# A change to a kernel

A Trainium2 kernel in Tile. Each change is traced through the code before it is run; then its result is given, and at the end why.

## The inputs

The reference program's inputs, by name, type and shape:

~~~text
x: float32 [4, 256, 64, 64]
L0_conv_smooth_w: float32 [256, 256, 3, 3]
L0_conv_smooth_b: float32 [256]
L0_conv_gn1_w: float32 [256]
L0_conv_gn1_b: float32 [256]
L0_conv_g_w: float32 [128, 256]
L0_conv_g_b: float32 [128]
L0_conv_theta_w: float32 [128, 256]
L0_conv_theta_b: float32 [128]
L0_conv_phi_w: float32 [128, 256]
L0_conv_phi_b: float32 [128]
L0_conv_w_w: float32 [256, 128]
L0_conv_w_b: float32 [256]
L0_conv_gn2_w: float32 [256]
L0_conv_gn2_b: float32 [256]
L1_conv_g_norm: float32 [1, 256, 1, 1]
L1_conv_w_qkv: float32 [384, 256]
L1_conv_w_out: float32 [256, 128]
L1_conv_b_out: float32 [256]
L1_conv_g_out: float32 [1, 256, 1, 1]
L2_conv_Wd1: float32 [8, 256]
L2_conv_bd1: float32 [8]
L2_conv_Wd2: float32 [2304, 8]
L2_conv_bd2: float32 [2304]
L2_conv_Wp1: float32 [8, 256]
L2_conv_bp1: float32 [8]
L2_conv_Wp2: float32 [65536, 8]
L2_conv_bp2: float32 [65536]
L2_conv_bias: float32 [256]
L3_conv_experts: float32 [4, 256, 256, 1, 1]
L3_conv_w1: float32 [64, 256]
L3_conv_w2: float32 [4, 64]
~~~

## The kernel

This version passes the check below. Parts that the changes do not touch are left out, as marked.

~~~python
from contextlib import ExitStack
import concourse.bass as bass
import concourse.tile as tile
from concourse import mybir
from concourse.masks import make_identity
from concourse._compat import with_exitstack
F32 = mybir.dt.float32
AF = mybir.ActivationFunctionType
ALU = mybir.AluOpType
AX = mybir.AxisListType
P = 128
NH = 2
HW = 64
N = HW * HW
CH = 1024
RB = 8
HEADS, HD = 4, 32
HID = HEADS * HD
# ... lines 19 to 31 left out
class Chain:
    def __init__(self, layers, rate=1.0, held=()):
        self.layers, self.rate, self.due = layers(self), rate, []
        self.held, self.unsettled = held, []
    def fill(self, n):
        for _ in range(min(n, len(self.held))):
            self.unsettled.append(self.held.pop(0)())
# ... lines 39 to 42 left out
    def later(self, n, f):
        self.due.append((n, f))
# ... lines 45 to 51 left out
            if k <= 0:
                f()
    def steps(self):
        credit = 0.0
        for part in (self.layers, self.pending()):
            for n in part:
                credit += n * self.rate
                while credit >= 1:
                    credit -= 1
                    yield
                    self.tick()
@with_exitstack
def conv_preact_fast(ctx: ExitStack, tc: tile.TileContext, guard, x, wc, wtpg, ww, wqkv, wout, w1cat, wd2,
                     bd2, wp2, bp2, experts, rw1, rw2, vec, btp, bg, bo, b1cat, out):
    nc = tc.nc
    B = x.shape[0]
    cp = ctx.enter_context(tc.tile_pool(name="const", bufs=1))
# ... lines 69 to 76 stand in the diff
    def filter_tile(name):
        return wk.tile([P, NH, NH * P], F32, tag="u", name=name, bufs=3)
    def junk():
        return wk.tile([P, 512], F32, tag="junk", name="junk")
    def bank(name):
        return pp.tile([P, 512], F32, tag="bank", name=name, bufs=8)
    def tt(o, a, b, op):
        nc.vector.tensor_tensor(o, a, b, op)
    def stt(o, a, s, b, op0, op1):
        nc.vector.scalar_tensor_tensor(o, a, s, b, op0, op1)
    def add_by_dma(o, i):
        nc.gpsimd.dma_start(out=o, in_=i, accum_op=ALU.add)
    xp = cp.tile([P, NH, HW + 2, HW], F32, name="xp")
    big_all = cp.tile([P, NH, (HW + 2) * RW], F32, name="big")
    big = big_all[:, :, 0:N]
    tpg = cp.tile([P, 3, N], F32, name="tpg")
    ra = cp.tile([P, NH, IY, RW], F32, name="ra")
# ... lines 94 to 121 left out
    wqkv_s = resident("wqkv_s", wqkv)
# ... lines 123 to 138 left out
    ident = cp.tile([P, P], F32, name="ident")
    make_identity(nc, ident)
    ones = cp.tile([P, P], F32, name="ones")
    nc.gpsimd.memset(ones, 1.0)
    half = cp.tile([P, 8], F32, name="half")
    nc.gpsimd.memset(half, -0.5)
    def block_average(name, k):
        member = sp.tile([P, P // k], F32, name=name + "_m", bufs=1)
        nc.vector.tensor_reduce(member, ident.rearrange("p (g k) -> p g k", k=k), AX.X, ALU.add)
        t = cp.tile([P, P], F32, name=name)
        nc.vector.tensor_scalar(t.rearrange("p (g k) -> p g k", k=k),
                                member.unsqueeze(2).to_broadcast([P, P // k, k]), 1.0 / k, None, ALU.mult)
        return t
    same = cp.tile([HT * HP, 2 * R], F32, name="same")
    tt(same, ident[0:HT * HP, 0:2 * R], ident[0:HT * HP, HP:HP + 2 * R], ALU.add)
    for t in range(2, HT):
        tt(same, same, ident[0:HT * HP, t * HP:t * HP + 2 * R], ALU.add)
    avg32 = block_average("avg32", HD)
    avg8 = block_average("avg8", 8)
    def rsqrt(o, v):
        nc.gpsimd.tensor_tensor(o, v, half[:, 0:v.shape[1]], ALU.pow)
    gains = cp.tile([P, 2, NH], F32, name="gains")
    def scale_weights(w):
        nc.vector.tensor_scalar(bo_s, bo_s, 1.0 / HEADS, None, ALU.mult)
        nc.vector.tensor_scalar(gains, vec_s[:, V_GN:V_GN + 2, :], float(NH * P) ** 0.5, None, ALU.mult)
        for h in range(NH):
            nc.vector.tensor_scalar(wqkv_s[:, h, :], wqkv_s[:, h, :], gains[:, 0, h:h + 1], None, ALU.mult)
        yield 1.5
        ps = bank("ps_wn")
        for h in range(NH):
            sq = k2("wsq")
            nc.scalar.activation(sq[:, 0:2 * HID], wqkv_s[:, h, 0:2 * HID], AF.Square)
            yield 1
            nc.tensor.matmul(ps[:, 0:2 * HID], ones, sq[:, 0:2 * HID], start=(h == 0), stop=(h == NH - 1))
        wmax = sp.tile([P, 1], F32, name="wmax", bufs=1)
        nc.vector.tensor_reduce(wmax, ps[:, 0:2 * HID], AX.X, ALU.max)
# ... lines 175 to 183 left out
    rc = big.rearrange("p h (i n) -> p h i n", n=MY * HW)[:, :, :, 2 * HW:3 * HW + 2]
    def filter_down(rows):
        for h in range(NH):
# ... lines 187 to 189 left out
            elif rows == (5,):
                nc.scalar.copy(u1[:, 5, h], w[2])
            elif rows == (1, 2):
                ends, mid = k4("ends")[:, 0:3 * NH * P], k4("mid")[:, 0:3 * NH * P]
                nc.scalar.mul(mid, w[1], 1 / 6)
                tt(ends, w[0], w[2], ALU.add)
                stt(u1[:, 1, h], ends, -1 / 6, mid, ALU.mult, ALU.subtract)
                stt(u1[:, 2, h], ends, -1 / 6, mid, ALU.mult, ALU.add)
            else:
                far, mid = k4("far")[:, 0:3 * NH * P], k4("mid2")[:, 0:3 * NH * P]
                nc.scalar.mul(far, w[2], 1 / 6)
                nc.scalar.mul(mid, w[1], 1 / 12)
                stt(far, w[0], 1 / 24, far, ALU.mult, ALU.add)
# ... lines 203 to 207 left out
    def filter_across(a):
        ends = u1[:, a].rearrange("p h (j o) -> p h j o", j=3)
        s, mid = (t.rearrange("p (h o) -> p h o", h=NH)
                  for t in (wk.tile([P, 512], F32, tag="inv", name="ends2"), k2("middle") if a == 4 else junk()))
        if a == 2:
            t = k4("both_u").rearrange("p (b h o) -> p b h o", b=2, h=NH)
            both = [t[:, b] for b in range(2)]
        else:
            both = [k2("both_u").rearrange("p (h o) -> p h o", h=NH) if a == 4 else filter_tile("both_u") for _ in range(2)]
        nc.scalar.mul(mid, ends[:, :, 1], 0.5)
        tt(s, ends[:, :, 0], ends[:, :, 2], ALU.add)
        stt(both[0], s, 0.5, mid, ALU.mult, ALU.add)
        stt(both[1], s, 0.5, mid, ALU.mult, ALU.subtract)
# ... lines 221 to 223 left out
    def filters_across(w):
# ... lines 225 to 231 left out
        for a in range(TY):
            t = loaded[a]
            f = big[:, a % 2, n:n + (TX - 2) * NH * NH * P].rearrange("p (k h o) -> p k h o", k=TX - 2, h=NH)
            first, mid, last = (t[:, :, j, :] for j in range(3))
# ... lines 236 to 245 left out
        return sp.tile([P, NH, 8, 6], F32, name="st")
# ... lines 247 to 275 left out
        rstd = sp.tile([P, NH], F32, name="rstd")
# ... lines 277 to 281 left out
    def norm_bias(gm, rstd, shift):
        nb = sp.tile([P, NH], F32, name="nb")
# ... lines 284 to 297 left out
    def negated(gm, rstd):
        nb = sp.tile([P, NH], F32, name="nb")
# ... lines 300 to 311 left out
        mul, add, sub = ALU.mult, ALU.add, ALU.subtract
# ... lines 313 to 327 left out
    def across_plain(k, rows):
# ... lines 329 to 331 left out
        first, second, op = ((0, 2, ALU.subtract), (1, 2, ALU.add), (2, 1, ALU.subtract), (1, 3, ALU.subtract))[k]
# ... lines 333 to 338 left out
        mul, add, sub = ALU.mult, ALU.add, ALU.subtract
# ... lines 340 to 366 left out
    def joiner(st, factor=None):
# ... lines 368 to 405 left out
        def row_products(a, rows):
            banks = []
# ... lines 408 to 427 left out
    def planar_joiner(st):
# ... lines 429 to 433 left out
        def products(pair, v, u):
            banks = []
# ... lines 436 to 477 left out
    def normalise_planar(gm, rstd):
        nb = negated(gm, rstd)
# ... lines 480 to 492 left out
    def normalise(gm, rstd):
        nb = negated(gm, rstd)
        for q in range(4):
# ... lines 496 to 498 left out
            nc.scalar.activation(xin[:, 1, rows, :], xin[:, 1, rows, :], AF.Identity,
                                 bias=nb[:, 1:2], scale=rstd[:, 1:2])
# ... lines 501 to 504 left out
    def normed_relu(w, b, st):
        bias = vec_s[:, V_SB, :]
        _, gm, rstd = yield from group_finish(st, avg32, 1e-5, bias)
        sc, sh = affine(gm, rstd, vec_s[:, V_G1W, :], vec_s[:, V_G1B, :], bias, 1.0)
        if b == 1:
            for s in range(2):
                tiles = bass.ts(s, IY // 2)
                for h in range(NH):
                    for k in range(MY):
                        nc.scalar.activation(
                            image[:, h, tiles, k, :].rearrange("p i (t j) -> p i j t", j=MX),
                            outs[:, h, k].rearrange("p j (i t) -> p i j t", t=IX)[:, tiles], AF.Relu,
                            bias=sh[:, h:h + 1], scale=sc[:, h:h + 1])
# ... lines 518 to 528 left out
        _, gm, rstd = yield from input_stats()
# ... lines 530 to 582 left out
        _, gm, rstd = yield from input_stats()
# ... lines 584 to 641 left out
    def convolve_first(w):
# ... lines 643 to 648 left out
        _, gm, rstd = yield from input_stats()
# ... lines 650 to 669 left out
        for row, rows in ((3, rc), (4, rb)):
            this = across_all(row, rows)
# ... lines 672 to 692 left out
        for oh in range(NH):
# ... lines 694 to 697 left out
            for k in (1, 2):
                for i, f in enumerate((AF.Identity, AF.Square)):
                    nc.scalar.activation(k4("about").rearrange("p (y x) -> p y x", x=HW), image[:, oh, :, k, :], f,
                                         bias=minus[:, oh:oh + 1], accum_out=sums[:, i, oh, k - 1:k])
        for i, (y, ps) in enumerate(y3):
# ... lines 703 to 706 left out
        def moments():
            mv = sp.tile([P, NH, 2], F32, name="mv")
            both = sp.tile([P, 2, NH], F32, name="both_m", bufs=1)
            sq = sp.tile([P, NH], F32, name="sq_m", bufs=1)
# ... lines 711 to 750 left out
    def residual_known():
        nc.vector.tensor_scalar(factors[:, 0, :], vec_s[:, V_G2W, :], 0.1, None, ALU.mult)
        nc.vector.tensor_scalar(factors[:, 1, :], vec_s[:, V_G2B, :], 0.1, None, ALU.mult)
        res_mv.append(sp.tile([P, NH, 2], F32, name="rmv", bufs=1))
# ... lines 755 to 757 left out
    def attend(b):
        probs, todo = {}, []
        st = wy_stats[b] = sp.tile([P, NH, 8, 6], F32, name="wy_st")
        def multiply(q, h, wt, xc):
            nc.vector.scalar_tensor_tensor(xc[:, h, :], wt[:, h, :], pivot_in[:, h:h + 1], xc[:, h, :], ALU.add, ALU.mult,
                                           accum_out=joint[:, h, q:q + 1])
# ... lines 764 to 796 left out
        def ended_by_dram(q, py, tot):
            at = b * NQ + q
            inv = wk.tile([P, 512], F32, tag="inv", name="inv")
            nc.vector.scalar_tensor_tensor(inv, tot[:, 0:512], 1.0, tot[:, 512:CH], ALU.mult, ALU.add,
                                           accum_out=guard[:, 0, at:at + 1])
# ... lines 802 to 831 left out
        def ended(q, py, tot, xc):
            at = b * NQ + q
            inv = wk.tile([P, 512], F32, tag="inv", name="inv")
            nc.vector.scalar_tensor_tensor(inv, tot[:, 0:512], 1.0, tot[:, 512:CH], ALU.mult, ALU.add,
                                           accum_out=guard[:, 0, at:at + 1])
            yield
            pss = bank("pss")
            nc.tensor.matmul(pss, ones, inv, start=True, stop=True)
            wt = k4("wt").rearrange("p (h n) -> p h n", h=NH)
            if at == B * NQ - 1:
                yt = k2("yt")
                nc.scalar.copy(yt, py)
                banks = [bank("ps_wy") for _ in range(NH)]
                for h in range(NH):
                    nc.tensor.matmul(banks[h], ww_s[:, bass.ts(h, P)], yt, start=True, stop=True)
                yield
                nc.vector.reciprocal(inv, pss)
                for h in range(NH):
                    tt(wt[:, h, :], banks[h], inv, ALU.mult)
                nc.scalar.activation(junk(), inv, AF.Copy, accum_out=guard[:, 1, at:at + 1])
                yield
            else:
                yield
                nc.vector.reciprocal(inv, pss)
                yt = k2("yt")
                tt(yt, py, inv, ALU.mult)
                yield
                nc.scalar.activation(junk(), inv, AF.Copy, accum_out=guard[:, 1, at:at + 1])
                for h in range(NH):
                    ps = bank("ps_wy")
                    nc.tensor.matmul(ps, ww_s[:, bass.ts(h, P)], yt, start=True, stop=True)
                    nc.scalar.copy(wt[:, h, :], ps)
# ... lines 864 to 867 left out
        for i in range(NQ * NM):
            q, m = divmod(i, NM)
            if m == 0:
                py = bank("py")
                tot = k4("tot")
# ... lines 873 to 894 left out
    def nonlocal_out(w, b, big, k4, xs_in):
        PARTS = [(c, h) for c in range(N // CH) for h in range(NH)]
        def load_parts(i):
            c, h = PARTS[i]
            wy = (k4 if xs_in is None else pool4)("wy")
            nc.sync.dma_start(out=wy, in_=wy_d[b, h, :, bass.ts(c, CH)])
            if xs_in is not None:
                return wy, xs_in[:, h, bass.ts(c, CH)]
            xs = k4("xs")
            nc.sync.dma_start(out=xs, in_=xs_d[b, h, :, bass.ts(c, CH)])
            return wy, xs
        parts = [load_parts(i) for i in range(2 if xs_in is None else 4)]
        bias = vec_s[:, V_WB, :]
        st, between = stats_tile(), ()
        if xs_in is not None:
            yield 1
            between = last_block
        wmv, gm, rstd = yield from group_finish(wy_stats[b], avg32, 1e-5, bias, between)
        def added(i, sc):
            c, h = PARTS[i]
            wy, xs = parts[i]
            stt(big[:, h, bass.ts(c, CH)], wy, sc[:, h:h + 1], xs, ALU.mult, ALU.add)
        if xs_in is not None:
# ... lines 918 to 925 left out
            tt(off, off, bias, ALU.subtract)
            nc.vector.tensor_reduce(cov, joint, AX.X, ALU.add)
            tt(off, off, rmv[:, :, 0], ALU.mult)
            stt(cov, cov, 1.0 / N, off, ALU.mult, ALU.subtract)
# ... lines 930 to 934 left out
            def variance():
                tt(var, wmv[:, :, 1], sc, ALU.mult)
                stt(var, cov, 2.0, var, ALU.mult, ALU.add)
# ... lines 938 to 940 left out
            def shift():
                tt(sh, bias, gm, ALU.subtract)
                tt(sh, sh, sc, ALU.mult)
                tt(sh, sh, factors[:, 1, :], ALU.add)
            def on_the_way():
                for s in range(2):
                    for h in range(NH):
                        cols = bass.ts(s, 512)
                        wy, xs = parts[h]
                        stt(big[:, h, cols], wy[:, cols], sc[:, h:h + 1], xs[:, cols], ALU.mult, ALU.add)
# ... lines 951 to 961 left out
        sc, sh = affine(gm, rstd, vec_s[:, V_G2W, :], vec_s[:, V_G2B, :], bias, 0.1)
        w.fill(2)
        for i, (c, h) in enumerate(PARTS):
            added(i, sc)
            if i + 2 < len(PARTS):
                parts.append(load_parts(i + 2))
            yield 0.6
            for s in range(2):
                nc.vector.bn_stats(st[:, h, 2 * c + s, :], big[:, h, bass.ts(2 * c + s, 512)])
            yield 0.6
        w.settle()
        return st, sh, None
    def linear_attention(w, b, big, qT, k4, st, sh, sums):
        alone = sums is not None
        if alone:
            sh, shift = sh
            def at_last():
                next(sums)
                shift()
            _, gm, rstd = yield from group_finish(st, avg8, 1e-5, None, (lambda: next(sums), at_last))
        else:
            _, gm, rstd = yield from group_finish(st, avg8, 1e-5, sh)
        nb = norm_bias(gm, rstd, sh)
        pctx = bank("ps_ctx")
        NC = N // 512
# ... lines 987 to 1046 stand in the diff
            if c + 1 < NC:
                ahead = normed(c + 1)
# ... lines 1049 to 1072 stand in the diff
        w2 = k2("w2")[:, 0:NH * P]
        stt(w2, pw[:, 0:NH * P], HD * float(HD) ** -0.5, bo_s, ALU.mult, ALU.add)
        w.settle()
        yield 1
        st = stats_tile()
        def outputs(c):
            zr = sp.tile([P, 4], F32, name="zr", bufs=3)
            banks = []
            for s in range(2):
                ps = bank("ps_o").rearrange("p (j o) -> p j o", j=2)
                for j in range(2):
                    nc.tensor.matmul(ps[:, j, :], qT[:, bass.ts(4 * c + 2 * s + j, P)], w2, start=True, stop=True)
                for j in range(2):
                    nc.scalar.activation(junk()[:, 0:NH * P], ps[:, j, :], AF.Square, accum_out=zr[:, 2 * s + j:2 * s + j + 1])
                banks.append(ps)
            return zr, banks
        def root(zr):
            nc.vector.tensor_scalar(zr, zr, 1e-24, None, ALU.max)
            rsqrt(zr, zr)
        def scaled(zr, banks):
            z = k4("z").rearrange("p (j o) -> p j o", j=4)
            if alone:
                for j in range(4):
                    src = banks[j // 2][:, j % 2, :]
                    if j < 3:
                        nc.scalar.activation(z[:, j, :], src, AF.Copy, scale=zr[:, j:j + 1])
# ... lines 1099 to 1101 left out
            for s in range(2):
                tt(z[:, bass.ts(s, 2), :], banks[s], zr[:, bass.ts(s, 2)].unsqueeze(2).to_broadcast([P, 2, NH * P]), ALU.mult)
            return z
        def added(c, z, halves=range(NH)):
            cols = bass.ts(c, 512)
            for h in halves:
                pt = bank("ps_zt")
                for j in range(4):
                    nc.tensor.transpose(pt[:, bass.ts(j, P)], z[:, j, bass.ts(h, P)], ident)
                stt(big[:, h, cols], pt, gains[:, 1, h:h + 1], big[:, h, cols], ALU.mult, ALU.add)
                nc.vector.bn_stats(st[:, h, c, :], big[:, h, cols])
        if alone:
            this, last = outputs(0), None
            root(this[0])
            for c in range(NC):
                after = outputs(c + 1) if c + 1 < NC else None
                if after is not None:
                    root(after[0])
                z = scaled(*this)
                if last is not None:
                    added(c - 1, last)
                this, last = after, z
# ... lines 1124 to 1127 left out
            added(NC - 1, last)
# ... lines 1129 to 1131 left out
        for c in range(NC):
# ... lines 1133 to 1135 left out
            if last is not None:
# ... lines 1137 to 1143 left out
        added(NC - 1, last)
        return st
    TAPS = [(i, j) for i in range(3) for j in range(3) if (i, j) != (1, 1)]
    def generated(w, b, big, k4, st, sh, diag):
        mv, gm, rstd = yield from group_finish(st, avg8, 1e-5, sh)
        pivot = sp.tile([P, NH], F32, name="pivot", bufs=1)
        tt(pivot, sh, mv[:, :, 0], ALU.subtract)
        nb = norm_bias(gm, rstd, sh)
# ... lines 1152 to 1154 left out
        tt(w1n, w1_s, rstd.unsqueeze(2).to_broadcast([P, NH, HP]), ALU.mult)
# ... lines 1156 to 1164 left out
        pk = k2("pk")
# ... lines 1166 to 1170 left out
        def hidden(g):
            blocks = list(range(g * HT, min((g + 1) * HT, N // 512)))
            ps = bank("ps_h")
            for h in range(NH):
                for t, c in enumerate(blocks):
                    nc.tensor.matmul(ps[bass.ts(t, HP), :], w1n[:, h, :], big[:, h, bass.ts(c, 512)],
                                     start=(h == 0), stop=(h == NH - 1))
            rows = slice(0, len(blocks) * HP)
            nc.scalar.activation(junk()[rows, :], ps[rows, :], AF.Relu, bias=b1n[rows, :], accum_out=hs[rows, g:g + 1])
        for c in range(N // 512):
# ... lines 1181 to 1183 left out
            normed = xin[:, h, bass.ts(q, CH // HW), :], big[:, h, bass.ts(q, CH)].rearrange("p (y x) -> p y x", x=HW)
            if diag is not None and (h == 1 or q > 1):
                nc.vector.tensor_scalar(*normed, rstd[:, h:h + 1], nb[:, h:h + 1], ALU.mult, ALU.add)
            else:
                nc.scalar.activation(*normed, AF.Identity, bias=nb[:, h:h + 1], scale=rstd[:, h:h + 1])
# ... lines 1189 to 1198 left out
        nc.tensor.matmul(ppl[:, 0:2 * R], ones[0:HT * HP, :], pd, start=True, stop=True)
# ... lines 1200 to 1202 left out
        dkp = k2("dkp")[:, 0:NH * 9 * R].rearrange("p (k r) -> p k r", r=R)
        tt(dkp, wd2_s, pb[:, 0:R].unsqueeze(1).to_broadcast([P, NH * 9, R]), ALU.mult)
# ... lines 1205 to 1207 left out
        if diag is None:
# ... lines 1209 to 1241 left out
        def pointwise_added(c, res):
            cols = bass.ts(c, 512)
            for oh in range(NH):
# ... lines 1245 to 1247 left out
                else:
                    nc.vector.scalar_tensor_tensor(big[:, oh, cols], res[oh], 1.0, big[:, oh, cols], ALU.mult, ALU.add,
                                                   accum_out=sums[:, 0, oh, c:c + 1])
                    nc.scalar.activation(junk(), big[:, oh, cols], AF.Square, bias=pivot[:, oh:oh + 1],
                                         accum_out=sums[:, 1, oh, c:c + 1])
        def taps(i, some=TAPS, over=slice(0, CH // HW)):
# ... lines 1254 to 1283 left out
        def in_order(mine):
            dw[mine[0]] = centre(mine[0])
            slices = [load_wp2(0), load_wp2(1)]
            for n, i in enumerate(mine):
# ... lines 1288 to 1298 left out
                if h == NH - 1:
                    d = [dw[2 * c + h] for h in range(NH)]
                    for s in range(2):
                        w.later(1 + s, lambda c=c, s=s, d=d: pointwise(c, s, d))
            yield 2
            yield from w.pending()
        def shared_out():
            slices = [load_wp2(j) for j in range(R // 2)]
            yield from w.pending()
            products = taps_by_products([(1, TAPS[:6]), (3, TAPS), (5, TAPS)])
            dw[0] = centre(0)
            for k in range(9):
                nc.scalar.activation(diag[:, k, :], ident, AF.Copy, scale=dk[:, 9 + k:10 + k])
# ... lines 1312 to 1350 left out
            banks = [[bank("ps_pw") for _ in range(NH)] for _ in range(2)]
            def half(s, h):
                for oh in range(NH):
                    nc.tensor.matmul(banks[s][oh], pk[:, h * NH * P + oh * P:h * NH * P + (oh + 1) * P],
# ... lines 1355 to 1363 left out
            for s in range(2):
                pointwise_added(6 + s, banks[s])
        if diag is None:
            yield from in_order(range(len(PARTS)))
        else:
            yield from shared_out()
# ... lines 1370 to 1372 left out
    def mixed(w, b, big, k4, st, sh, held):
        ex = []
        for j in range(NE // 2):
            ex.append(pool4("ex").rearrange("p (k o) -> p k o", k=2))
            nc.sync.dma_start(out=ex[j], in_=experts[:, bass.ts(j, 2), :])
        mv, gm, rstd = yield from group_finish(st, avg8, 1e-5, sh)
# ... lines 1379 to 1389 left out
        hb = k2("hb")[0:EH, 0:P]
        nc.vector.tensor_scalar(hb, ones[0:EH, :], hid, None, ALU.mult)
# ... lines 1392 to 1398 left out
        nc.scalar.activation(al, pl[:, 0:NE], AF.Exp, bias=nm, accum_out=asum)
        nc.vector.reciprocal(asum, asum)
# ... lines 1401 to 1405 left out
        mix = k2("wm").rearrange("p (h o) -> p h o", h=NH)
        wm = []
        for h in range(NH):
            wm.append(mix[:, h, :] if held is None else filter_tile("wmh")[:, 0, :])
            for j in range(NE):
# ... lines 1411 to 1413 left out
                else:
                    stt(wm[h], e, scales[:, h, j:j + 1], wm[h], ALU.mult, ALU.add)
# ... lines 1416 to 1419 left out
        def bias():
# ... lines 1421 to 1426 left out
        def multiply(ps, c, oh, h):
            nc.tensor.matmul(ps, wm[h][:, bass.ts(oh, P)], big[:, h, bass.ts(c, 512)], start=(h == 0), stop=(h == NH - 1))
        def adder(ps, c, oh):
            def added():
                res, cols = k2("res"), bass.ts(c, 512)
                stt(res, ps, b3[:, oh:oh + 1], big[:, oh, cols], ALU.add, ALU.add)
                return lambda: nc.sync.dma_start(out=out[b, bass.ts(oh, P), cols], in_=res)
            return added
        def product(c, oh):
            ps = bank("ps_ex")
            for h in range(NH):
                multiply(ps, c, oh, h)
            return adder(ps, c, oh)
        pieces = [(c, oh) for c in range(N // 512) for oh in range(NH)]
        if held is not None:
            bias()
            for c, oh in pieces:
                held.append(lambda c=c, oh=oh: lambda added=product(c, oh): added()())
            return
        w.settle()
        first = [bank("ps_ex") for _ in range(4)]
        for h in range(NH):
            for ps, (c, oh) in zip(first, pieces):
# ... lines 1450 to 1461 stand in the diff
            st = yield from linear_attention(w, b, big, qT, k4, st, sh, sums)
            st, sh = yield from generated(w, b, big, k4, st, sh if sums is None else sh[0], diag)
            if b + 2 < B:
                load_x(b + 2)
            elif b + 2 == B:
                for h in range(NH):
                    for q in range(2):
                        half_image = bass.ts(q, N // 2)
                        nc.sync.dma_start(out=x_cols[:, h, half_image], in_=xs_d[b + 1, h, :, half_image])
            yield from mixed(w, b, big, k4, st, sh, held)
        return layers
    def both(*parts):
        def layers(w):
            for part in parts:
                yield from part(w)
        return layers
# ... lines 1478 to 1481 left out
    def in_turns(spare, pool):
        count = iter(range(1 << 20))
        def take(name):
            i = next(count)
# ... lines 1486 to 1488 left out
    with tc.manual_schedule(engines={E.PE, E.Activation, E.DVE, E.Pool, E.SP}):
        run(Chain(convolve_first).steps())
        run(project())
        for b in range(B - 1):
            attention = attend(b)
            parts = [tail(b - 1, big, qT), lambda w: convolve(w, b + 1)] if b > 0 else [
# ... lines 1495 to 1501 left out
        held = []
# ... lines 1503 to 1505 left out
        run(Chain(tail(B - 2, big, qT, held=held), 1.24).steps(), attention)
        end = Chain(tail(B - 1, tpg[:, 0:NH, :], tpg[:, NH, :], in_turns(spare, k4), diag, x_cols), held=held)
# ... lines 1508 to 1511 left out
        for part, _ in enumerate(attention):
# ... lines 1513 to 1517 left out
def conv_preact_general(ctx: ExitStack, tc: tile.TileContext, x, wc, wtpg, ww, wqkv, wout, w1cat, wd2,
                       bd2, wp2, bp2, experts, rw1, rw2, vec, btp, bg, bo, b1cat, out):
    nc = tc.nc
    B = x.shape[0]
    cp = ctx.enter_context(tc.tile_pool(name="const", bufs=1))
    slots = ctx.enter_context(tc.tile_pool(name="slots", bufs=9))
    tp = ctx.enter_context(tc.tile_pool(name="trans", bufs=2))
    sp = ctx.enter_context(tc.tile_pool(name="small", bufs=3))
# ... lines 1526 to 1529 left out
        return slots.tile([P, N], F32, tag="slot", name=name)
    def wide(name):
        return psf.tile([P, CH], F32, tag="wide", name=name)
    def bank(name):
        return pst.tile([P, 512], F32, tag="bank", name=name)
    def acc(name):
        return psa.tile([P, 512], F32, tag="acc", name=name)
    def load_x(b):
        halves = []
        for h in range(NH):
# ... lines 1540 to 1543 left out
            halves.append(t)
# ... lines 1545 to 1555 left out
    wqkv_s = resident("wqkv_s", wqkv)
# ... lines 1557 to 1568 left out
    ident = cp.tile([P, P], F32, name="ident")
    make_identity(nc, ident)
    ones = cp.tile([P, P], F32, name="ones")
    nc.gpsimd.memset(ones, 1.0)
    def block_diagonal(name, k):
        member = cp.tile([P, P // k], F32, name=name + "_m")
        nc.vector.tensor_reduce(member, ident.rearrange("p (g k) -> p g k", k=k), AX.X, ALU.add)
        t = cp.tile([P, P], F32, name=name)
        nc.vector.tensor_copy(t.rearrange("p (g k) -> p g k", k=k),
                              member.unsqueeze(2).to_broadcast([P, P // k, k]))
        return t
    mask32 = block_diagonal("mask32", HD)
    avg32 = cp.tile([P, P], F32, name="avg32")
    nc.vector.tensor_scalar(avg32, mask32, 1.0 / 32, None, ALU.mult)
# ... lines 1583 to 1586 left out
    for h in range(NH):
        nc.vector.tensor_scalar(wqkv_s[:, h, :], wqkv_s[:, h, :], gains[:, 0, h:h + 1], None, ALU.mult)
# ... lines 1589 to 1605 left out
        rstd = sp.tile([P, NH], F32, name="rstd")
# ... lines 1607 to 1637 left out
    def attention(b, theta, phi, g):
        NJ = N // CH
        for grp in range(N // 256):
            pT = [slot(f"pT_{b}_{grp}_{k}").rearrange("p (m n) -> p m n", n=256) for k in range(2)]
            for half in range(2):
# ... lines 1643 to 1646 left out
                for j in range(NJ):
# ... lines 1648 to 1652 left out
                    nc.scalar.activation(pr[:, bass.ts(j, CH)], ps, AF.Exp, bias=nm[:, j:j + 1],
                                         accum_out=es[:, j:j + 1])
# ... lines 1655 to 1663 left out
                for j in range(NJ):
                    cols = bass.ts(j, CH)
                    nc.vector.tensor_scalar(pr[:, cols], pr[:, cols], w[:, j:j + 1], None, ALU.mult)
                    for s in range(2):
                        q = 2 * j + s
                        pt = bank("ps_pt")
# ... lines 1670 to 1682 left out
    def layer0(b, r):
        _, gm, rstd = group_stats(r, avg8, 1e-5)
        xn = normalised(r, gm, rstd, f"xn0_{b}")
        xs = []
        for oh in range(NH):
# ... lines 1688 to 1702 left out
        _, gm, rstd = group_stats(xs, avg32, 1e-5)
        sc, sh = affine(gm, rstd, vec_s[:, V_G1W, :], vec_s[:, V_G1B, :], 1.0)
        for c in range(N // CH):
            for h in range(NH):
                cols = bass.ts(c, CH)
                nc.scalar.activation(xs[h][:, cols], xs[h][:, cols], AF.Relu,
                                     bias=sh[:, h:h + 1], scale=sc[:, h:h + 1])
# ... lines 1710 to 1735 left out
        for oh in range(NH):
# ... lines 1737 to 1744 left out
        _, gm, rstd = group_stats(wy, avg32, 1e-5)
        sc, sh = affine(gm, rstd, vec_s[:, V_G2W, :], vec_s[:, V_G2B, :], 0.1)
        for h in range(NH):
            for c in range(N // CH):
                cols = bass.ts(c, CH)
                nc.scalar.activation(wy[h][:, cols], wy[h][:, cols], AF.Identity,
                                     bias=sh[:, h:h + 1], scale=sc[:, h:h + 1])
                nc.vector.tensor_tensor(r[h][:, cols], r[h][:, cols], wy[h][:, cols], ALU.add)
    def layer1(b, r):
        NB = N // P
        _, gm, rstd = group_stats(r, avg8, 1e-5)
        xg = normalised(r, gm, rstd, f"xg_{b}")
        pss = acc("ps_ss")
        for c in range(N // 512):
            sq = tp.tile([P, NH, 512], F32, tag="t4k", name="sq")
# ... lines 1760 to 1765 left out
        rinv = sp.tile([P, NB], F32, name="rinv")
# ... lines 1767 to 1770 left out
        for j2 in range(NB // 2):
# ... lines 1772 to 1780 left out
            for s in range(2):
                j = 2 * j2 + s
                nc.scalar.activation(v[:, bass.ts(j, HID)], ps[:, s, bass.ts(2, HID)], AF.Copy,
                                     scale=rinv[:, j:j + 1])
        qT = slot(f"qT_{b}")
        G = 8
        for c in range(NB // G):
# ... lines 1788 to 1797 left out
            for s in range(2):
                pt = bank("ps_qt")
# ... lines 1800 to 1819 left out
        pctx = acc("ps_ctx")
        for j in range(NB):
            nc.tensor.matmul(pctx[:, 0:P], v[:, bass.ts(j, P)], k[:, bass.ts(j, P)],
                             start=(j == 0), stop=(j == NB - 1))
        pks = acc("ps_ks")
        for j in range(NB):
            nc.tensor.matmul(pks[:, 0:1], k[:, bass.ts(j, P)], ones[:, 0:1], start=(j == 0), stop=(j == NB - 1))
        cm = sp.tile([P, P], F32, name="cm", bufs=1)
        nc.vector.tensor_tensor(cm, pctx[:, 0:P], mask32, ALU.mult)
        rk = sp.tile([P, 1], F32, name="rk")
        nc.vector.reciprocal(rk, pks[:, 0:1])
        pw = acc("ps_w2")
        nc.tensor.matmul(pw[:, 0:NH * P], cm, wout_s, start=True, stop=True)
        w2 = sp.tile([P, NH * P], F32, name="w2", bufs=1)
        nc.vector.tensor_scalar(w2, pw[:, 0:NH * P], rk, float(HD) ** -0.5, ALU.mult, ALU.mult)
        for c in range(NB // 4):
# ... lines 1836 to 1839 left out
            nc.vector.tensor_tensor(z, ps, bo_s.unsqueeze(1).to_broadcast([P, 4, NH * P]), ALU.add)
            zr = sp.tile([P, 4], F32, name="zr")
            for j in range(4):
                junk = tp.tile([P, NH * P], F32, tag="junk", name="junk")
                nc.scalar.activation(junk, z[:, j, :], AF.Square, accum_out=zr[:, j:j + 1])
            nc.vector.tensor_scalar(zr, zr, 1e-24, None, ALU.max)
            nc.scalar.activation(zr, zr, AF.Sqrt)
            nc.vector.reciprocal(zr, zr)
            nc.vector.tensor_tensor(z, z, zr.unsqueeze(2).to_broadcast([P, 4, NH * P]), ALU.mult)
            for h in range(NH):
                pt = bank("ps_zt")
                for j in range(4):
                    nc.tensor.transpose(pt[:, bass.ts(j, P)], z[:, j, bass.ts(h, P)], ident)
                cols = bass.ts(c, 512)
                nc.vector.scalar_tensor_tensor(r[h][:, cols], pt, gains[:, 1, h:h + 1], r[h][:, cols],
                                               ALU.mult, ALU.add)
    def layer2(b, r):
        wp2_s = slot(f"wp2_{b}").rearrange("p (r o) -> p r o", r=R)
        nc.sync.dma_start(out=wp2_s, in_=wp2)
        _, gm, rstd = group_stats(r, avg8, 1e-5)
        xn = normalised(r, gm, rstd, f"xn2_{b}")
        hs = sp.tile([2 * R, 8], F32, name="hs")
        for c in range(8):
# ... lines 1863 to 1866 left out
            junk = tp.tile([P, 512], F32, tag="junk2", name="junk2")
            nc.scalar.activation(junk[0:2 * R, :], ps[0:2 * R, :], AF.Relu, bias=b1_s, accum_out=hs[:, c:c + 1])
# ... lines 1869 to 1872 left out
        nc.vector.tensor_scalar(pd, ident[0:2 * R, 0:2 * R], pooled, None, ALU.mult)
        pp = acc("ps_pool")
        nc.tensor.matmul(pp[:, 0:2 * R], ones[0:2 * R, :], pd, start=True, stop=True)
# ... lines 1876 to 1878 left out
        nc.vector.tensor_tensor(dkp, wd2_s, pb[:, 0:R].unsqueeze(1).to_broadcast([P, NH * 9, R]), ALU.mult)
# ... lines 1880 to 1912 left out
    def layer3(b, r):
        ex = slot(f"ex_{b}")[:, 0:NE * NH * NH * P].rearrange("p (k o) -> p k o", k=NE)
        nc.sync.dma_start(out=ex, in_=experts)
        mv, gm, rstd = group_stats(r, avg8, 1e-5)
# ... lines 1917 to 1925 left out
        nc.vector.tensor_scalar(hb, ones[0:EH, :], hid, None, ALU.mult)
# ... lines 1927 to 1932 left out
        nc.scalar.activation(al, pl[:, 0:NE], AF.Exp, bias=nm, accum_out=asum)
        nc.vector.reciprocal(asum, asum)
# ... lines 1935 to 1940 left out
        xg = normalised(r, gm, rstd, f"xn3_{b}")
        for c in range(N // CH):
            for oh in range(NH):
                ps = wide("ps_ex")
                for s in range(2):
                    for h in range(NH):
                        nc.tensor.matmul(ps[:, bass.ts(s, 512)], wm[:, h, bass.ts(oh, P)],
                                         xg[h][:, bass.ts(2 * c + s, 512)], start=(h == 0), stop=(h == NH - 1))
                cols = bass.ts(c, CH)
                nc.vector.tensor_tensor(r[oh][:, cols], ps, r[oh][:, cols], ALU.add)
                nc.gpsimd.dma_start(out=out[b, bass.ts(oh, P), cols], in_=r[oh][:, cols])
    for b in range(B):
        layer0(b, r)
        layer1(b, r)
        layer2(b, r)
        ahead = load_x(b + 1) if b + 1 < B else None
        layer3(b, r)
        r = ahead
@with_exitstack
def conv_preact_kernel(ctx: ExitStack, tc: tile.TileContext, *args):
    nc = tc.nc
    B = args[0].shape[0]
    gp = ctx.enter_context(tc.tile_pool(name="guard", bufs=1))
    guard = gp.tile([P, 2, B * NQ + 1], F32, name="guard")
    conv_preact_fast(tc, guard, *args)
    fit = gp.tile([P, 2, B * NQ + 1], F32, name="fit")
    for side in range(2):
# ... lines 1968 to 1978 stand in the diff
    with tc.If(in_range < 1):
        conv_preact_general(tc, *args)
def _laid_out(i):
    import numpy as np
    def halves(v):
        return v.reshape(NH, P).T
    C = NH * P
    b = i["x"].shape[0]
    tpg = np.stack([i["L0_conv_theta_w"], i["L0_conv_phi_w"], i["L0_conv_g_w"]])
    vec = np.stack([halves(np.asarray(i[k]).reshape(C)) for k in (
        "L0_conv_smooth_b", "L0_conv_gn1_w", "L0_conv_gn1_b", "L0_conv_w_b", "L0_conv_gn2_w", "L0_conv_gn2_b",
        "L1_conv_g_norm", "L1_conv_g_out", "L2_conv_bias")], axis=1)
    return {
        "x": i["x"].reshape(b, C, N),
        "wc": i["L0_conv_smooth_w"].reshape(C, NH, P, 9).transpose(2, 1, 3, 0),
        "wtpg": tpg.reshape(3, P, NH, P).transpose(3, 2, 0, 1),
        "ww": i["L0_conv_w_w"].T,
        "wqkv": i["L1_conv_w_qkv"].reshape(3 * HID, NH, P).transpose(2, 1, 0),
# ... lines 1997 to 2011 left out
def kernel(**inputs):
# ... lines 2013 to 2015 left out
    from concourse import mybir as _mybir
    from concourse.bass_utils import run_bass_kernel_spmd as _run
    nc = _bacc.Bacc("TRN2", target_bir_lowering=False, num_devices=1)
    arrays, args = {}, []
    for name, a in _laid_out({k: _np.asarray(v) for k, v in inputs.items()}).items():
        a = _np.ascontiguousarray(a)
        arrays[f"in_{name}_dram"] = a
        args.append(nc.dram_tensor(f"in_{name}_dram", a.shape, _mybir.dt.from_np(a.dtype), kind="ExternalInput").ap())
    shape = inputs["x"].shape
    args.append(nc.dram_tensor("out_0_dram", (shape[0], NH * P, N), _mybir.dt.float32, kind="ExternalOutput").ap())
# ... lines 2026 to 2029 left out
~~~

## The check

Each version is built for the chip and then run in the instruction-level simulator with its race detector on. The run must end, and the outputs must be finite and agree with the reference within bounds. A version can fail by a data race, a semaphore race, a deadlock, NaN or inf, wrong values, a read of memory that it has not written, or a refusal by the build. The simulator fills memory that was never written with NaN and refuses most reads of bytes that still belong to an earlier tile. Tile gives a tile its slot at its first write; tiles of one tag take their slots in the order in which the code first writes them, while other ready work may be reordered; a deadlock over slots is found when the kernel is built.

## Change 1, to the kernel above

~~~diff
--- before.py
+++ after.py
@@ -69,8 +69,10 @@
     wk = ctx.enter_context(tc.tile_pool(name="work", bufs=1))
     sp = ctx.enter_context(tc.tile_pool(name="small", bufs=2))
     pp = ctx.enter_context(tc.tile_pool(name="ps", bufs=1, space=bass.MemoryType.PSUM))
+    def k4_wide(name):
+        return wk.tile([P, CH + 4], F32, tag="k4", name=name, bufs=9)
     def k4(name):
-        return wk.tile([P, CH], F32, tag="k4", name=name, bufs=9)
+        return k4_wide(name)[:, 0:CH]
     pool4 = k4
     def k2(name):
         return wk.tile([P, 512], F32, tag="k2", name=name, bufs=4)
@@ -987,60 +989,65 @@
         def normed(c):
             cols = bass.ts(c, 512)
             xg = k4("xg").rearrange("p (h n) -> p h n", h=NH)
+            nc.scalar.activation(xg[:, 0, :], big[:, 0, cols], AF.Identity, bias=nb[:, 0:1], scale=rstd[:, 0:1])
+            nc.vector.tensor_scalar(xg[:, 1, :], big[:, 1, cols], rstd[:, 1:2], nb[:, 1:2], ALU.mult, ALU.add)
+            return xg
+        def turned(xg):
+            rinv = sp.tile([P, 4], F32, name="rinv", bufs=4)
+            banks = []
+            for s in range(2):
+                ps = bank("ps_xt").rearrange("p (j c) -> p j c", j=2)
+                for j in range(2):
+                    for h in range(NH):
+                        nc.tensor.transpose(ps[:, j, bass.ts(h, P)], xg[:, h, bass.ts(2 * s + j, P)], ident)
+                for j in range(2):
+                    nc.scalar.activation(junk()[:, 0:NH * P], ps[:, j, :], AF.Square, accum_out=rinv[:, 2 * s + j:2 * s + j + 1])
+                banks.append(ps)
+            nc.vector.tensor_scalar(rinv, rinv, 1e-24, None, ALU.max)
+            rsqrt(rinv, rinv)
+            return rinv, banks
+        def tokens(rinv, banks):
+            xt = k4_wide("xt").rearrange("p (j c) -> p j c", j=4)
+            nc.gpsimd.memset(xt[:, :, NH * P:NH * P + 1], 1.0)
+            for s in range(2):
+                tt(xt[:, bass.ts(s, 2), 0:NH * P], banks[s],
+                   rinv[:, bass.ts(s, 2)].unsqueeze(2).to_broadcast([P, 2, NH * P]), ALU.mult)
+            return xt
+        def product(xg, j):
+            ps = bank("ps_qk")
             for h in range(NH):
-                nc.scalar.activation(xg[:, h, :], big[:, h, cols], AF.Identity, bias=nb[:, h:h + 1], scale=rstd[:, h:h + 1])
-            sq = k4("sq").rearrange("p (h n) -> p h n", h=NH)
-            nc.scalar.activation(sq, xg, AF.Square)
-            s2 = k2("s2")
-            tt(s2, sq[:, 0, :], sq[:, 1, :], ALU.add)
-            return xg, s2
-        def norms(s2):
-            ps = bank("ps_ss")
+                nc.tensor.matmul(ps[:, 0:2 * HID], xg[:, h, bass.ts(j, P)], wqkv_s[:, h, 0:2 * HID],
+                                 start=(h == 0), stop=(h == NH - 1))
+            return ps
+        def qk_of(xg, rinv, first=()):
+            qk = k4("qk").rearrange("p (j o) -> p j o", j=4)
             for j in range(4):
-                nc.tensor.matmul(ps[:, j:j + 1], s2[:, bass.ts(j, P)], ones[:, 0:1], start=True, stop=True)
-            rinv = sp.tile([P, 4], F32, name="rinv", bufs=4)
-            nc.vector.tensor_scalar(rinv, ps[:, 0:4], 1e-24, None, ALU.max)
-            rsqrt(rinv, rinv)
-            return rinv
-        def product(xg, j):
-            ps = bank("ps_qkv")
-            for h in range(NH):
-                nc.tensor.matmul(ps[:, 0:3 * HID], xg[:, h, bass.ts(j, P)], wqkv_s[:, h, :], start=(h == 0), stop=(h == NH - 1))
-            return ps
-        def qkv(xg, s2, rinv, first=None):
-            qk = k4("qk").rearrange("p (j o) -> p j o", j=4)
-            v1 = k4("v1")[:, 0:4 * (P + 1)].rearrange("p (j o) -> p j o", j=4)
-            nc.gpsimd.memset(v1[:, :, P:P + 1], 1.0)
-            for j in range(4):
-                ps = first if j == 0 and first is not None else product(xg, j)
-                if rinv is None:
-                    rinv = norms(s2)
+                ps = first[j] if j < len(first) else product(xg, j)
                 nc.scalar.activation(qk[:, j, :], ps[:, 0:2 * HID], AF.Exp, scale=rinv[:, j:j + 1])
-                nc.scalar.activation(v1[:, j, 0:P], ps[:, 2 * HID:3 * HID], AF.Copy, scale=rinv[:, j:j + 1])
                 yield 0.125
             q = qk[:, :, 0:HID].rearrange("p j (g d) -> p j g d", d=HD)
             qs = sp.tile([P, 4, HEADS], F32, name="qs", bufs=3)
             nc.vector.tensor_reduce(qs, q, AX.X, ALU.add)
             nc.vector.reciprocal(qs, qs)
             tt(q, q, qs.unsqueeze(3).to_broadcast([P, 4, HEADS, HD]), ALU.mult)
-            return qk, v1
-        def context(c, qk, v1):
+            return qk
+        def context(c, qk, xt):
             pt = bank("ps_qt")
             for j in range(4):
                 nc.tensor.transpose(pt[:, bass.ts(j, P)], qk[:, j, 0:HID], ident)
             nc.scalar.copy(qT[:, bass.ts(c, 512)], pt)
             for j in range(4):
-                nc.tensor.matmul(pctx[:, 0:P + 1], qk[:, j, HID:2 * HID], v1[:, j, :],
+                nc.tensor.matmul(pctx[:, 0:NH * P + 1], qk[:, j, HID:2 * HID], xt[:, j, :],
                                  start=(c == 0 and j == 0), stop=(c == NC - 1 and j == 3))
         if alone:
             w.fill(1)
         w.settle()
-        ahead = normed(0)
-        ready = *ahead, None
+        xg, first = normed(0), ()
+        rinv, banks = turned(xg)
         if alone:
-            first = product(ahead[0], 0)
+            first = [product(xg, 0)]
             next(sums)
-            ready = *ahead, norms(ahead[1]), first
+        xt = tokens(rinv, banks)
         yield 1
         last = None
         for c in range(NC):
@@ -1049,24 +1056,35 @@
             if alone:
                 next(sums, None)
             yield 0.5
-            this = yield from qkv(*ready)
+            this = (yield from qk_of(xg, rinv, first)), xt
+            first = ()
             if c + 1 < NC:
-                ready = *ahead, norms(ahead[1])
+                xg = ahead
+                rinv, banks = turned(xg)
             if last is not None:
                 context(c - 1, *last)
+            if c + 1 < NC:
+                xt = tokens(rinv, banks)
             last = this
         yield 1
         context(NC - 1, *last)
         w.fill(1)
         rk = sp.tile([P, 1], F32, name="rk", bufs=1)
-        nc.vector.reciprocal(rk, pctx[:, P:P + 1])
-        cm = k2("cm")[:, 0:P]
-        stt(cm, pctx[:, 0:P], rk, avg32, ALU.mult, ALU.mult)
+        nc.vector.reciprocal(rk, pctx[:, NH * P:NH * P + 1])
+        cx = k2("cx")[:, 0:NH * P]
+        nc.vector.tensor_scalar(cx, pctx[:, 0:NH * P], rk, None, ALU.mult)
         yield 1
-        pt = bank("ps_cm")
-        nc.tensor.transpose(pt[:, 0:P], cm, ident)
+        pt = bank("ps_cx")
+        for h in range(NH):
+            nc.tensor.transpose(pt[:, bass.ts(h, P)], cx[:, bass.ts(h, P)], ident)
+        cxT = k2("cxT")[:, 0:NH * P]
+        nc.scalar.copy(cxT, pt[:, 0:NH * P])
+        yield 1
+        pe = bank("ps_cm")
+        for h in range(NH):
+            nc.tensor.matmul(pe[:, 0:P], wqkv_s[:, h, 2 * HID:3 * HID], cxT[:, bass.ts(h, P)], start=(h == 0), stop=(h == NH - 1))
         cmT = k2("cmT")[:, 0:P]
-        nc.scalar.copy(cmT, pt[:, 0:P])
+        tt(cmT, pe[:, 0:P], avg32, ALU.mult)
         yield 1
         pw = bank("ps_w2")
         nc.tensor.matmul(pw[:, 0:NH * P], cmT, wout_s, start=True, stop=True)
@@ -1450,12 +1468,14 @@
                 multiply(ps, c, oh, h)
             if h == 0:
                 bias()
-        for ps, (c, oh) in zip(first, pieces):
-            w.later(1, adder(ps, c, oh)())
+        stores = []
+        for i, (c, oh) in enumerate(pieces):
+            stores.append((adder(first[i], c, oh) if i < len(first) else product(c, oh))())
+            if i >= 2:
+                stores.pop(0)()
             yield 0.1
-        for c, oh in pieces[4:]:
-            w.later(1, product(c, oh)())
-            yield 0.1
+        for store in stores:
+            w.later(1, store)
     def tail(b, big, qT, k4=k4, diag=None, xs_in=None, held=None):
         def layers(w):
             st, sh, sums = yield from nonlocal_out(w, b, big, k4, xs_in)
@@ -1968,11 +1988,11 @@
         nc.vector.tensor_scalar(fit[:, side, :], guard[:, side, :], GUARD_MAX[side], None, ALU.is_le)
     low = gp.tile([P, 1], F32, name="low")
     nc.vector.tensor_reduce(low, fit.rearrange("p s k -> p (s k)"), AX.X, ALU.min)
-    every = gp.tile([P, P], F32, name="every")
+    every = gp.tile([P, 32], F32, name="every")
     nc.gpsimd.memset(every, 1.0)
-    good = gp.tile([P, 1], mybir.dt.int32, name="good")
+    good = gp.tile([32, 1], mybir.dt.int32, name="good")
     with tc.tile_pool(name="guard_ps", bufs=1, space=bass.MemoryType.PSUM) as gps:
-        count = gps.tile([P, 1], F32, name="count")
+        count = gps.tile([32, 1], F32, name="count")
         nc.tensor.matmul(count, every, low, start=True, stop=True)
         nc.vector.tensor_scalar(good, count, P - 0.5, None, ALU.is_ge)
     in_range = nc.values_load(good[0:1, 0:1], min_val=0, max_val=1)
~~~

### Trace

1. The hunks in order.
 - Pool tag "k4" in `wk`: width goes from 1024 to 1028 fp32, 9 slots. `k4` returns the slice `[:, 0:CH]`; `k4_wide` returns the whole tile.
 - Linear attention, `normed` to `context`: the norm comes from PE transposes (`ps_xt`, two banks) with ACT squares. `xt` replaces `v1`. `ps_qk` has 256 columns. `pctx` has 257 columns.
 - Loop and ending: `turned` and `tokens` are placed around `context`. `cx`, `cxT` and `cmT` use tag "k2"; `ps_cx` and `ps_cm` use tag "bank".
 - `mixed`: output stores go through a list `stores` with a lag of two.
 - Guard: `every` is [P, 32]; `good` and `count` are [32, 1].

2. Space. Nine slots grow by 16 bytes each, 144 in all. If each slot is padded to a multiple of 32 bytes, 4112 becomes 4128 and the growth is 288. `every` shrinks from 512 to 128 bytes per partition, freeing 384, and `guard` stays open while the fast body is built. The sum does not grow.

3. `k4` now hands out a slice. Users call `.rearrange`, index it, or pass it to a DMA or straight to an instruction. `k2("dkp")[:, 0:NH * 9 * R].rearrange(...)` already does this on a slice. Views such as `"p (h n) -> p h n"` split a contiguous 1024, so each row stays inside its slot.

4. `xt` layout. 1028 / 4 = 257, so `"p (j c) -> p j c"` with j=4 gives [128, 4, 257]. Who writes each column before `rhs = xt[:, j, :]`? `memset(xt[:, :, 256:257], 1.0)` fills column 256. The two `tt` calls, s=0 for j 0..1 and s=1 for j 2..3, fill columns 0..255. All 1028 are written. GpSimd touches only SBUF here, and each `tt` has one PSUM tensor, so the VectorE limit of one PSUM input is kept.

5. `turned`. For s=0, j=0, h=0 and 1 the transposes fill columns 0..127 and 128..255; j=1 fills 256..511. The bank is full, 2 KiB. Does a later transpose clearing the has_written bits hurt an earlier one? The Trainium skill's PSUM page says that only bits are cleared and not data, and nothing accumulates here. ACT Square writes `rinv` columns 0,1 (s=0) and 2,3 (s=1), so all four exist before `tensor_scalar(rinv, ...)`. ACT and VectorE both read this bank, which the same page warns is a collision if simultaneous. Here `tokens` multiplies by `rinv`, whose chain passes through those Squares, then VectorE and Pool, so the reads are ordered by data.

6. `normed`: ACT writes half 0 and VectorE half 1, each with its own `rstd` and `nb` column; both scalars are fp32. The PE reads wait for both through the tile.

7. Loop trips with NC = 8. Before the loop: `xg`=0, `rinv, banks`=0, `xt`=0; alone adds `first=[product(xg,0)]`. At c=0, `qk_of(xg, rinv, first)` takes `first[0]` for j=0 and makes products for j=1..3; `this` holds xt 0, then `first=()`. Next come `turned(ahead)` for block 1 and `tokens` for block 1. At c=4, qk 4 is paired with xt 4, `context(3)` consumes qk 3 and xt 3, then xt 5 is made. At c=7 no turn happens, `context(6)` runs, then `context(7)` after the loop. Pairing and `rinv` agree on every trip; four `rinv` slots cover at most two needed.

8. Accumulation. `start` is true only at c=0, j=0; `stop` at c=7, j=3. The output is 257 × 4 = 1028 bytes, inside one bank. `pctx` owns its slot, so no other group's start clears its bits.

9. Algebra. `pctx[k, ch]` sums exp(k) times the normalised token; column 256 sums exp(k). `cx` divides by it. The transposes give `cxT[ch, k]` for each half. `pe = sum_h Wv[ch, v].T @ cxT[ch, k]` has shape [v, k]. Formerly `cm[k, v] * avg32` was transposed to [v, k]. `avg32` is symmetric, so the mask agrees, and the gains are in `wqkv_s` for the V columns as before. The value projection moves past the token sum, which is linear. `tt(cmT, pe, avg32)` has one PSUM input.

10. Banks: can eight run out? At the tightest point of this loop `pctx`, two `ps_xt` and `ps_qt` are open, four, with no yield between `turned` and `tokens`. Alone adds one `ps_qk` at the start. After the loop, one filled product, `pctx`, `ps_cx` and `ps_cm` come in sequence. The score banks of `attend` are left out; the printed `py`, `pss` and `ps_wy` are few. Each `ps_xt` is read by instructions emitted before the generator next yields, so its release needs nothing later.

11. Slots of "k4". At qk c the live set is xg c, xg c+1, xt c, xt c-1, qk c-1 and qk c: six. The old loop held the same six with `v1`, plus `sq`. `xt` c+1 is allocated after `context(c-1)` has been emitted, so that pair's release does not depend on it. In the last tail `xt` comes always from `wk`, while `xg` and `qk` pass through `in_turns`, whose body is left out. Even with four `wy`, two `xt` and two of the alternating tiles, eight would be held against nine. No cycle shows.

12. "k2" chain: `cx` dies at its transposes, `cxT` at the `pe` matmuls, `cmT` at `pw`. Each reader is emitted before the next needs a slot; four slots suffice.

13. `mixed`. `(adder(first[i], c, oh) if i < 4 else product(c, oh))()` runs the `stt` and returns the store. i=0,1 queue; i=2 queues a third and issues store 0; i=15 issues store 13; 14 and 15 go to `w.later(1, store)`. At most three `res` lack an issued store, against four slots. `store` is passed as a value and each closure has its own `res` and `cols`, so there is no late binding. All 16 pieces are stored once.

14. Guard: lhsT [128, 32], rhs [128, 1] gives [32, 1]; each row counts 128 when all pass. `good[0:1, 0:1]` is written by the compare.

15. Forecast. The riskiest new access is the second reading of the `ps_xt` banks in `tokens`, which `rinv` orders after the Squares; the full-row matmul read of `xt` is closed by the memset together with the two `tt` calls. What remains uncertain is slot pressure through the omitted `in_turns` and `attend` lines. The version should pass.

Verdict before the run: it passes the check (chance of passing: 82 in 100).

### Result

The version passed the check. It also gave the right result on a Trainium2 chip.

## Why change 1 passed

A near version deadlocked:

~~~text
DeadlockException: Deadlock detected!
Tile res_5229 (needed by I-5230, InstTensorScalarPtr from kernel.py::88) is waiting for a slot of tag 'k2' of pool 'work' (bufs=4); all of that tag's slots are held by res_5214, res_5219, res_5224, wm_5135.
Tile ps_ex_5261 (needed by I-5262, InstMatmult from kernel.py::1446) is waiting for a slot of tag 'bank' of pool 'ps' (bufs=8); all of that tag's slots are held by ps_ex_5226, ps_ex_5231, ps_ex_5236, ps_ex_5241, ps_ex_5246, ps_ex_5251, ps_ex_5256, py_5074.
If the tiles on a line above must be live at the same time, raise bufs= for their tag or give some of them another tag.
  line 2044, in kernel: with _tile.TileContext(nc) as tc:
~~~

From that version to this one:

~~~diff
--- before.py
+++ after.py
@@ -1469,10 +1469,12 @@
             if h == 0:
                 bias()
-        for ps, (c, oh) in zip(first, pieces):
-            w.later(1, adder(ps, c, oh)())
+        stores = []
+        for i, (c, oh) in enumerate(pieces):
+            stores.append((adder(first[i], c, oh) if i < len(first) else product(c, oh))())
+            if i >= 2:
+                stores.pop(0)()
             yield 0.1
-        for c, oh in pieces[4:]:
-            w.later(1, product(c, oh)())
-            yield 0.1
+        for store in stores:
+            w.later(1, store)
     def tail(b, big, qT, k4=k4, diag=None, xs_in=None, held=None):
         def layers(w):
~~~

The place most likely to break is the output loop of `mixed` with `held` equal to None. Each `res = k2("res")` keeps its slot until its store has read it, and tag "k2" has four slots. `mix = k2("wm")` holds one until the last product, so three remain for `res`.

In this version trip i writes `res` i while only the stores of i-2 and i-1 are unissued: `wm` plus three `res`, exactly four. `if i >= 2: stores.pop(0)()` then issues store i-2 before the next `res` is written. The last two stores wait, but no `res` follows.

The near version gave each store to `w.later(1, ...)` with `yield 0.1`. At rate 1.0, the default of `Chain` (the rate of this run is not printed), about ten pieces pass per tick. The message shows the slots: `res_5214`, `res_5219`, `res_5224` and `wm_5135` hold all of "k2" while `res_5229` waits. Ids from `ps_ex_5226` to `ps_ex_5261` rise by five, the size of a tile, two matmuls, a `res` and its `stt`, so no store seems to lie between. Seven undrained `ps_ex` and `py_5074` then fill the banks.

What holds the late stores is not named. Likely they stand on SP behind work that needs PE past I-5262. The slot rule comes from the message and code. The kernel before the change has this same output loop and passes, so the deferral alone does not deadlock; what else in change 1 tips it is not shown.

The trace in hindsight. The forecast was right. Step 13 decided it, by running the store lag: i=2 issues store 0, i=15 issues store 13. However, "At most three `res` lack an issued store, against four slots" leaves out `wm`, which also holds a "k2" slot; the margin is zero, with three `res` plus `wm` filling four. Step 13 also omits `yt = k2("yt")` of `attend`, which shares the tag; whether a `yt` is live during this loop is not printed. Step 15 therefore named `ps_xt` as riskiest, where the near run points at the stores. Step 11 rested on the left-out `in_turns`, and step 10 on left-out lines of `attend`; the build's success settles both doubts about slots. The chip run gave the right result.

To carry over. When stores of rotating tiles are deferred, count the tiles written before each store is issued, and add every longer-lived tile of the same tag, such as `wm` beside `res`, before comparing with `bufs`.
